# A change to a kernel

A Trainium2 kernel in raw Bass for eight cores. Each change is traced through the code before it is run; then its result is given, and at the end why.

## The inputs

From the reference program:

~~~python
kernel_name = 'mk_seq_postln_d1_jaxref_2048_223c92'
~~~

The reference program's inputs, by name, type and shape, before any split over the cores:

~~~text
L0_attn_x: float32 [4, 4096, 2048]
L0_attn_W_Q: float32 [2048, 1536]
L0_attn_W_K: float32 [2048, 1536]
L0_attn_W_V: float32 [2048, 1536]
L0_attn_W_O: float32 [1536, 2048]
L0_attn_FK0: float32 [1792, 32]
L0_attn_PK0: float32 [4, 8, 64]
L0_attn_FV0: float32 [1792, 32]
L0_attn_PV0: float32 [4, 8, 64]
L0_attn_FK1: float32 [1024, 64]
L0_attn_PK1: float32 [8, 8, 64]
L0_attn_FV1: float32 [1024, 64]
L0_attn_PV1: float32 [8, 8, 64]
L0_ffn_w_gate: float32 [2048, 8192]
L0_ffn_w_up: float32 [2048, 8192]
L0_ffn_w_down: float32 [8192, 2048]
~~~

## The kernel

This version passes the check below. Parts that the changes do not touch are left out, as marked.

~~~python
import numpy as np
import ml_dtypes
from collections import deque
from contextlib import ExitStack
import concourse.bass as bass
import concourse.mybir as mybir
from concourse.bass_utils import run_bass_kernel_spmd
F32 = mybir.dt.float32
BF16 = mybir.dt.bfloat16
U16 = mybir.dt.uint16
AF = mybir.ActivationFunctionType
ALU = mybir.AluOpType
D = 2048
T = 4096
NCK = 16
HPN = 12
FF = 8192
EPS = 1e-5
ORDER_A = (6, 7, 4, 5, 2, 3, 0, 1)
GA = []
for b_, L_ in enumerate(ORDER_A):
    if L_ % 2 == 0:
# ... lines 23 to 25 left out
NA = len(GA)
GA_OF = {g: n for n, g in enumerate(GA)}
UNITS = [(s, hp) for hp in range(6) for s in range(4)] + [(s, hp) for s in range(4) for hp in range(6, 12)]
UNIT_OF = {w: u for u, w in enumerate(UNITS)}
NU = len(UNITS)
FIRST = [0]
for s_, _ in UNITS:
    FIRST.append(FIRST[-1] + 8 * s_ + 5)
NSTEP = FIRST[-1]
STEP_UNIT = [u for u in range(NU) for _ in range(FIRST[u + 1] - FIRST[u])]
NTASK = 30
def task_of(u):
    return UNITS[u][1] if u < 24 else u - 18
def last_unit(a):
    return 4 * a + 3 if a < 6 else a + 18
def pieces(n):
    s = UNITS[STEP_UNIT[n]][0]
    j = n - FIRST[STEP_UNIT[n]]
    if j < 8 * s:
        return ((j, 0, 512, 0),)
    own, oth = 8 * s, 8 * s + 4
    return (((own, 0, 512, 0),), ((oth, 0, 512, 0),),
            ((own + 1, 128, 384, 0), (own + 3, 384, 128, 384)),
            ((oth + 1, 128, 384, 0), (oth + 3, 384, 128, 384)),
            ((own + 2, 256, 256, 0), (oth + 2, 256, 256, 256)))[j - 8 * s]
def diagonal(n):
    d = n - FIRST[STEP_UNIT[n] + 1] + 5
    return d if d >= 0 else None
MASKED = []
for n_ in range(NSTEP):
    MASKED.append((MASKED[-1] if n_ else 0) + (diagonal(n_) is not None))
def wo_in(fm):
    return 2 if fm < 2 else (6 if fm < 8 else HPN)
WO_OFF = [0, 2048, 4096, 5888, 7680, 9472] + [11264 + 1024 * i for i in range(6)]
def wo_col(ho, fm):
    return WO_OFF[ho] + 128 * fm - (0 if ho < 2 else (256 if ho < 6 else 1024))
def n_atoms(item):
    return {"Q": 16, "K": 16, "V": 16, "norm": 2, "wo": 0, "sum": 16, "ssq": 16}[item[0]] + (
        wo_in(item[2]) if item[0] == "wo" else 0)
LEAD = 100.0
def schedule(rate1=3.3, rate2=2.3, bonus=7.0):
# ... lines 67 to 81 left out
    def emit(*w):
        out.append(w)
    def try_obload():
        while obq:
            s = obq[0]
            last = UNIT_OF[(s, 11)] if s < 3 else UNIT_OF[(3, 10)]
            if ("norm", last) not in done or ("V", 7, 7) not in done or (s == 3 and ("wo", 1, 15) not in done):
                return
            obq.popleft()
            emit("obload", s)
            later.append((now[0] + 30, s))
    def finished(it):
        done.add(it)
        kind = it[0]
        if it == ("Q", 6, 5):
            emit("woload", 0)
        if kind in "QKV" and it[2] == (7 if kind == "V" else 5):
# ... lines 99 to 117 left out
        try_obload()
    def output(force=False):
        while later and (force or later[0][0] <= now[0]):
            s = later.popleft()[1]
            base.extend(("wo", s, fm) for fm in range(16 if s < 3 else 8))
            if s < 3:
                base.extend((("sum", s), ("ssq", s)))
    def start():
# ... lines 126 to 129 left out
        else:
            return False
        cur[1] = 0
        items.append(cur[0])
        if cur[0][0] == "sum":
            for fm in range(4):
                emit("sq", cur[0][1], fm)
        return True
    def pump(q):
        while q > 0:
# ... lines 140 to 153 left out
    def until(what):
        while what not in done:
            pump(1.0)
    def late(force=False):
        while apps and (force or apps[0][0] <= now[0]):
            w = apps.popleft()
            emit(*w[1:])
            if w[1:] == ("app", 0, 15):
                emit("xres", 2)
            if w[1:] == ("app", 1, 15):
                emit("xres", 3)
            if w[1:] == ("app", 2, 15):
                emit("x1store", 2)
    def row(force=False):
        while rows and (force or rows[0][0] <= now[0]) and (
                rows[0][1] == 0 or ("norm", rows[0][1] - 1) in done):
            u = rows.popleft()[1]
            emit("rows", u)
            norms.append((now[0] + 2, u))
    def load(a):
        if a >= 6:
            until(("V", 2 * UNITS[a + 18][0] + 1, 7))
        emit("load", a)
    def values(m):
# ... lines 178 to 181 left out
        if m == FIRST[u + 1] - 1:
            if u >= 3:
                while ("norm", u - 3) not in done:
                    row(True)
                    pump(1.0)
            emit("fo", u)
# ... lines 188 to 195 left out
    def mask(m):
        if diagonal(m) is not None:
            emit("mask", m)
    for n in range(0, NSTEP, 2):
# ... lines 200 to 211 left out
        if n:
            values(n - 2)
            values(n - 1)
    late(True)
    mask(NSTEP - 2)
    mask(NSTEP - 1)
    values(NSTEP - 2)
    values(NSTEP - 1)
    while ("wo", 3, 7) not in done:
        now[0] += 1
        row()
        output(True)
        pump(8.0)
        late(True)
    now[0] += 9
    row(True)
    now[0] += 9
    pump(2.0)
# ... lines 230 to 233 left out
    return out, items
SCHED, ITEMS = schedule()
ITEM_OF = {it: i for i, it in enumerate(ITEMS)}
def build_program():
    nc = bass.Bass("TRN2", target_bir_lowering=False)
    st = ExitStack()
    E = st.enter_context
    dt = nc.dram_tensor
    xb = dt("xb", [8, 128, 8192], F32, kind="ExternalInput").ap()
    w1q = dt("w1q", [128, 4608], F32, kind="ExternalInput").ap()
    w1k = dt("w1k", [128, 4608], F32, kind="ExternalInput").ap()
    w1v = dt("w1v", [128, 4608], F32, kind="ExternalInput").ap()
    w2q = dt("w2q", [128, 12288], F32, kind="ExternalInput").ap()
    w2k = dt("w2k", [128, 12288], F32, kind="ExternalInput").ap()
    w2v = dt("w2v", [128, 12288], F32, kind="ExternalInput").ap()
    wf = dt("wf", [128, 1920], F32, kind="ExternalInput").ap()
    pb0 = dt("pb0", [64, 256], F32, kind="ExternalInput").ap()
    pb1 = dt("pb1", [128, 512], F32, kind="ExternalInput").ap()
    wo = dt("wo", [128, 17408], F32, kind="ExternalInput").ap()
    wg = dt("wg", [64, 128, NCK * 128], F32, kind="ExternalInput").ap()
    wu = dt("wu", [64, 128, NCK * 128], F32, kind="ExternalInput").ap()
    wd = dt("wd", [16, 4, 128, 2048], F32, kind="ExternalInput").ap()
    msk = dt("msk", [128, 1536], BF16, kind="ExternalInput").ap()
    outT = dt("outT", [D, 2048], F32, kind="ExternalOutput").ap()
    kspill = dt("kspill", [HPN, 128, T], BF16, kind="Internal").ap()
    vspill = dt("vspill", [HPN, 128, 32 * 130], BF16, kind="Internal").ap()
    qspill = dt("qspill", [HPN, 128, 2048], BF16, kind="Internal").ap()
    ospill = dt("ospill", [4, HPN, 128, 512], BF16, kind="Internal").ap()
    x1spill = dt("x1spill", [128, 16384], BF16, kind="Internal").ap()
    NCOL = 104160
    ar = E(nc.sbuf_tensor("ar", [128, NCOL], BF16))
    def A(off, cols, r0=0, rows=128):
        return ar[r0:r0 + rows, off:off + cols]
    w2v_o, w2k_o, w2q_o = 0, 12288, 24576
    xblk_o, st_o, ST = 36864, 53248, 10304
    psk_o, psv_o, psq_o = 73856, 80000, 86240
    e_o, fo_o, osp_o, sm_o, rowb_o, msk_o = 89312, 94432, 97504, 99552, 101600, 102624
    w1q_o, w1k_o, w1v_o = st_o, st_o + 4608, st_o + 9216
    wf_o, pb0_o, pb1_o, cb_o = st_o + 13824, st_o + 15744, st_o + 16000, st_o + 16512
    wo_o, mom_o, sq_o, tmp1_o = 24576, 41984, 86240, 88288
    PSQ = (psq_o, e_o)
    OB = (0, 73856, 80000, 73856)
    XR = (45056, 16384)
    RC = 16384
    REG = (0, 16384, 32768, 63488, 79872)
    wring_o, NW = 53248, 5
    ab_o, s_o, mn_o = 49152, 96256, 98304
    sm32 = A(sm_o, 2048, rows=1).bitcast(F32)
    rowb = A(rowb_o, 1024, rows=1)
    mean1 = E(nc.sbuf_tensor("mean1", [128, 128], BF16))
    onesr = E(nc.sbuf_tensor("onesr", [1, 128], BF16))
    ps = E(nc.psum_tensor("ps", [128, 4096], F32))
    def bank(b, rows=128, cols=512, coff=0, r0=0):
        return ps[r0:r0 + rows, 512 * b + coff: 512 * b + coff + cols]
    def banks(b, n):
        return ps[:, b * 512:(b + n) * 512]
    S = lambda n: E(nc.semaphore(n))
    d_wq0, d_wq1, d_wf, d_wk, d_wv = S("d_wq0"), S("d_wq1"), S("d_wf"), S("d_wk"), S("d_wv")
    d_wt2, d_mk, d_wo = S("d_wt2"), S("d_mk"), S("d_wo")
    d_xp = [S("d_xp%d" % i) for i in range(3)]
    d_xb = [S("d_xb0"), S("d_xb1")]
    d_ks, d_vs, d_qs = [S("d_ks0"), S("d_ks1")], [S("d_vs0"), S("d_vs1")], [S("d_qs0"), S("d_qs1")]
    d_st = [S("d_st0"), S("d_st1")]
    d_os = [S("d_os%d" % i) for i in range(4)]
    d_ob, d_xr = [S("d_ob%d" % i) for i in range(4)], [S("d_xr0"), S("d_xr1")]
    d_w = [S("d_w%d" % i) for i in range(NW)]
    d_x1s = S("d_x1s")
    d_x1 = [S("d_x1%d" % i) for i in range(4)]
    d_so = [S("d_so0"), S("d_so1")]
    s_init, s_pg, s_ev = S("s_init"), S("s_pg"), S("s_ev")
    s_sc, s_exp, s_msk, s_av = S("s_sc"), S("s_exp"), S("s_msk"), S("s_av")
    s_fo, s_ln, s_rec = S("s_fo"), S("s_ln"), S("s_rec")
    s_sq, s_ssq, s_mm, s_rs, s_t1, s_app = S("s_sq"), S("s_ssq"), S("s_mm"), S("s_rs"), S("s_t1"), S("s_app")
    s_dv, s_pc, s_si, s_h, s_hs = S("s_dv"), S("s_pc"), S("s_si"), S("s_h"), S("s_hs")
    s_r2, s_q2, s_st2, s_mom, s_ml = S("s_r2"), S("s_q2"), S("s_st2"), S("s_mom"), S("s_ml")
    s_t2, s_ap2 = S("s_t2"), S("s_ap2")
    def f32(off, n):
        return A(off, 2 * n).bitcast(F32)
    def xblk(par):
        return A(xblk_o + par * 8192, 8192)
    def eslot(n):
        return A(e_o + (n % 5) * 1024, 1024)
    def fo(u):
        return A(fo_o + (u % 3) * 1024, 1024, rows=65)
    def kslot(a, kt, hd):
        return A(st_o + (a % 2) * ST + kt * 128, 128, r0=64 * hd, rows=64)
    def vslot(a, kt, hd):
        return A(st_o + (a % 2) * ST + 4096 + kt * 130 + 65 * hd, 65)
    def qslot(u, hd):
        a = task_of(u)
        return A(st_o + (a % 2) * ST + 8256 + (512 * UNITS[u][0] if a < 6 else 0), 512, r0=64 * hd, rows=64)
    def psv(slot):
        return A(psv_o + slot * 3120, 3120)
    def c_buf(b, i):
        return A(cb_o + (b % 2) * 1024 + 512 * i, 512, rows=64 if i == 0 else 128)
    def xres(s, fm):
        return A(XR[s % 2] + fm * 512, 512)
    def sqs(s, fm):
        return A(sq_o + (fm % 4) * 512, 512)
    def ev_item(it):
        return NA + ITEM_OF[it] + 1
    def o_count(k, upto):
        return sum(1 for u in range(upto + 1) if u % 4 == k)
    def w1(base, i, kc):
        return A(base + kc * 256 + i * 128, 128) if i < 2 else A(base + 512 + kc * 512 + (i - 2) * 128, 128)
    def pe_first(t):
        for n, (b, kind, i) in enumerate(GA):
            L = ORDER_A[b]
            x_ = xblk(b % 2)
            g = bank(n % 8)
            def xc(kc, c0=0, w=512):
                return x_[:, kc * 512 + c0: kc * 512 + c0 + w]
# ... lines 346 to 349 left out
            if kind == "Q":
# ... lines 351 to 357 left out
                for kc in range(nk):
                    mm = t.matmul(g, w1(w1q_o, i, kc), xc(kc), start=(kc == 0), stop=(kc == nk - 1))
            elif kind == "c":
                if b == 0 and i == 0:
# ... lines 362 to 364 left out
                for kc in range(lo, 16):
                    mm = t.matmul(bank(n % 8, rows=w), A(off + (kc - lo) * w, w), xc(kc),
                                  start=(kc == lo), stop=(kc == 15))
            elif kind == "K":
# ... lines 369 to 371 left out
                for kc in range(nk - 1):
                    t.matmul(g, w1(w1k_o, i, kc), xc(kc), start=(kc == 0), stop=False)
                if i < 2:
                    t.wait_ge(s_ev, GA_OF[(b, "c", 0)] + 1)
                    t.matmul(g, A(pb0_o + i * 128, 128, rows=32), c_buf(b, 0)[0:32, :], start=False, stop=False)
                else:
                    t.wait_ge(s_ev, GA_OF[(b, "c", 1)] + 1)
                    t.matmul(g, A(pb1_o + (i - 2) * 128, 128, rows=64), c_buf(b, 1)[0:64, :],
                             start=False, stop=False)
                mm = t.matmul(g, w1(w1k_o, i, nk - 1), xc(nk - 1), start=False, stop=True)
            else:
                if b == 0 and i == 0:
# ... lines 384 to 386 left out
                off = w1v_o + 512 * half
                g = bank(n % 8, cols=w)
                for kc in range(nk - 1):
                    t.matmul(g, xc(kc, ts * 128, 128), A(off + kc * w, w), start=(kc == 0), stop=False)
                if half == 0:
                    t.matmul(g, c_buf(b, 0)[32:64, ts * 128:(ts + 1) * 128], A(pb0_o, 256, r0=32, rows=32),
                             start=False, stop=False, tile_position=(32, 0))
                else:
                    t.matmul(g, c_buf(b, 1)[64:128, ts * 128:(ts + 1) * 128], A(pb1_o, 512, r0=64, rows=64),
                             start=False, stop=False, tile_position=(64, 0))
                mm = t.matmul(g, xc(nk - 1, ts * 128, 128), A(off + (nk - 1) * w, w), start=False, stop=True)
            mm.then_inc(s_pg, 1)
    def values_out(slot, ts, h0, nh):
        return psv(slot).rearrange("p (h t j x) -> p h t j x", h=6, t=4, j=2)[:, h0:h0 + nh, ts, :, 0:64]
    def values_in(b, nh):
        return bank(b, cols=128 * nh).rearrange("p (h j x) -> p h j x", h=nh, j=2)
    def dve_first(v):
        v.memset(mean1[:, :], 1.0 / 2048)
# ... lines 405 to 407 left out
        for n, (b, kind, i) in enumerate(GA):
            v.wait_ge(s_pg, n + 1)
            if kind == "Q":
                if i == 0 and b >= 4:
                    v.wait_ge(d_qs[b // 2 % 2], 16)
                ev = v.tensor_copy(A(PSQ[b // 2 % 2] + i * 512, 512), bank(n % 8))
            elif kind == "c":
                ev = v.tensor_copy(c_buf(b, i), bank(n % 8, rows=64 if i == 0 else 128))
            elif kind == "K":
                if i == 0 and b >= 2:
                    v.wait_ge(d_ks[b % 2], 16 * (b // 2))
                ev = v.tensor_copy(A(psk_o + (b % 2) * 3072 + i * 512, 512), bank(n % 8))
            else:
                if i == 0 and b >= 2:
                    v.wait_ge(d_vs[b % 2], 16 * (b // 2))
                h0, nh = (0, 2) if i % 2 == 0 else (2, 4)
                ev = v.tensor_copy(values_out(b % 2, i // 2, h0, nh), values_in(n % 8, nh))
            ev.then_inc(s_ev, 1)
    def store_k(sy, slot, L, h0):
        sy.dma_start(out=kspill[h0:h0 + 6, :, L * 512:(L + 1) * 512].rearrange("h p x -> p h x"),
                     in_=A(psk_o + slot * 3072, 3072).rearrange("p (h x) -> p h x", h=6)).then_inc(d_ks[slot], 16)
    def store_v(sy, slot, L, h0):
        sy.dma_start(out=vspill[h0:h0 + 6, :, L * 520:(L + 1) * 520].rearrange("h p x -> p h x"),
                     in_=psv(slot).rearrange("p (h x) -> p h x", h=6)).then_inc(d_vs[slot], 16)
    def store_q(sy, slot, s, h0):
        sy.dma_start(out=qspill[h0:h0 + 6, :, s * 512:(s + 1) * 512].rearrange("h p x -> p h x"),
                     in_=A(PSQ[slot], 3072).rearrange("p (h x) -> p h x", h=6)).then_inc(d_qs[slot], 16)
    def sp_first(sy):
        sy.dma_start(out=A(msk_o, 1536), in_=msk).then_inc(d_mk, 16)
        for b, L in enumerate(ORDER_A):
            if L % 2 == 0:
                sy.wait_ge(s_ev, GA_OF[(b, "Q", 5)] + 1)
                store_q(sy, b // 2 % 2, L // 2, 0)
            sy.wait_ge(s_ev, GA_OF[(b, "K", 5)] + 1)
            store_k(sy, b % 2, L, 0)
            sy.wait_ge(s_ev, GA_OF[(b, "V", 7)] + 1)
            store_v(sy, b % 2, L, 0)
    def pool_first(p):
        def xpart(L, par, c0, c1):
            return p.dma_start(out=xblk(par)[:, c0 * 512:c1 * 512], in_=xb[L, :, c0 * 512:c1 * 512])
        xpart(ORDER_A[0], 0, 0, 2).then_inc(d_xp[0], 16)
        p.dma_start(out=A(w1q_o, 512), in_=w1q[:, 0:512]).then_inc(d_wq0, 16)
        p.dma_start(out=A(w1q_o + 512, 4096), in_=w1q[:, 512:4608]).then_inc(d_wq1, 16)
        xpart(ORDER_A[0], 0, 2, 8).then_inc(d_xp[1], 16)
        xpart(ORDER_A[0], 0, 8, 16).then_inc(d_xp[2], 16)
        p.dma_start(out=A(wf_o, 1920), in_=wf).then_inc(d_wf, 16)
        p.dma_start(out=A(pb0_o, 256, rows=64), in_=pb0).then_inc(d_wf, 16)
        p.dma_start(out=A(pb1_o, 512), in_=pb1).then_inc(d_wf, 16)
        p.dma_start(out=A(w1k_o, 4608), in_=w1k).then_inc(d_wk, 16)
        p.dma_start(out=A(w1v_o, 4608), in_=w1v).then_inc(d_wv, 16)
        for b in range(1, 8):
            if b >= 2:
                p.wait_ge(s_pg, GA_OF[(b - 2, "V", 7)] + 1)
# ... lines 461 to 464 left out
    def pe_attention(t):
        t.wait_ge(s_ev, NA)
        t.wait_ge(d_wt2, 48)
        for what, *k in SCHED:
            if what == "sc":
                pe_scores(t, k[0])
            elif what == "av":
                pe_values(t, k[0])
            elif what == "atom":
                pe_atom(t, k[0], k[1])
    def pe_scores(t, n):
# ... lines 476 to 482 left out
        for pi, (kt, q0, w, c0) in enumerate(ps_):
            for hd in range(2):
                mm = t.matmul(bank(2 * (n % 2) + hd, cols=w, coff=c0), kslot(a, kt, hd),
                              qslot(u, hd)[:, q0:q0 + w], start=True, stop=True, tile_position=(64 * hd, 0))
        mm.then_inc(s_sc, 1)
    def pe_values(t, n):
        u = STEP_UNIT[n]
# ... lines 490 to 495 left out
        for hd in range(2):
            for pi, (kt, q0, w, c0) in enumerate(ps_):
                mm = t.matmul(bank(6 + hd, rows=65, cols=w, coff=q0), vslot(task_of(u), kt, hd),
                              eslot(n)[:, hd * 512 + c0: hd * 512 + c0 + w], start=(n == FIRST[u]),
                              stop=(n == FIRST[u + 1] - 1 and pi == len(ps_) - 1))
        mm.then_inc(s_av, 1)
    def pe_atom(t, gi, j):
        it = ITEMS[gi]
        kind, last = it[0], j == n_atoms(it) - 1
# ... lines 505 to 507 left out
        if kind in "QKV":
# ... lines 509 to 512 left out
            if kind == "V":
                ts, half = divmod(i, 2)
                w = 512 if half == 0 else 256
                mm = t.matmul(bank(b, cols=w), x_[:, j * 512 + ts * 128: j * 512 + (ts + 1) * 128],
                              A(w2v_o + j * 768 + 512 * half, w), start=(j == 0), stop=last)
            else:
                base = w2q_o if kind == "Q" else w2k_o
                mm = t.matmul(bank(b), A(base + j * 768 + i * 128, 128), x_[:, j * 512:(j + 1) * 512],
                              start=(j == 0), stop=last)
        elif kind == "norm":
            if j == 0:
                t.wait_ge(s_rec, it[1] + 1)
            mm = t.matmul(bank(b, rows=64, r0=64 * j), onesr[0:1, 0:64], rowb[0:1, 512 * j:512 * (j + 1)],
                          start=True, stop=True, tile_position=(0, 64 * j))
        elif kind == "wo":
            _, s, fm = it
# ... lines 529 to 531 left out
            if j == 11 and s == 3 and fm == 8:
                t.wait_ge(s_ev, ev_item(("norm", NU - 1)))
            mm = t.matmul(bank(b), A(wo_o + wo_col(j, fm), 128), A(OB[s] + j * 512, 512),
                          start=(j == 0), stop=last)
        elif kind == "sum":
            if j == 0:
                t.wait_ge(s_ev, ev_item(("wo", it[1], 15)))
            mm = t.matmul(bank(b), mean1[:, :], xres(it[1], j), start=(j == 0), stop=last)
        else:
            t.wait_ge(s_sq, 16 * it[1] + j + 1)
            mm = t.matmul(bank(b), mean1[:, :], sqs(it[1], j), start=(j == 0), stop=last)
            if not last:
                mm.then_inc(s_ssq, 1)
        if last:
            mm.then_inc(s_pg, 1)
    def act_attention(a):
        a.wait_ge(d_qs[1], 32)
        for what, *k in SCHED:
            if what == "exp":
                n = k[0]
                a.wait_ge(s_sc, n + 1)
                if n >= 5:
                    a.wait_ge(s_av, n - 4)
                a.activation(eslot(n), banks(2 * (n % 2), 2), AF.Exp, scale=0.125).then_inc(s_exp, 1)
            elif what == "rows":
                u = k[0]
                a.wait_ge(s_fo, u + 1)
                if u > 0:
                    a.wait_ge(s_rec, u)
                a.activation(sm32, A(fo_o + (u % 3) * 1024, 1024, r0=64, rows=1), AF.Ln).then_inc(s_ln, 1)
                a.wait_ge(s_ln, u + 1)
                if u > 0:
                    a.wait_ge(s_pg, ev_item(("norm", u - 1)))
                a.activation(rowb, sm32, AF.Exp, scale=-1.0).then_inc(s_rec, 1)
            elif what == "rstd":
                s = k[0]
                a.wait_ge(s_ev, ev_item(("ssq", s)))
                a.activation(f32(mom_o + 2048, 512), f32(mom_o + 1024, 512), AF.Ln).then_inc(s_rs, 1)
                a.wait_ge(s_rs, 2 * s + 1)
                a.activation(f32(mom_o + 2048, 512), f32(mom_o + 2048, 512), AF.Exp, scale=-0.5).then_inc(s_rs, 1)
    def dve_attention(v):
        v.wait_ge(d_mk, 16)
        for what, *k in SCHED:
            if what == "mask":
                dve_mask(v, k[0])
            elif what == "fo":
                u = k[0]
                v.wait_ge(s_av, FIRST[u + 1])
                if u >= 3:
                    v.wait_ge(s_ln, u - 2)
                    v.wait_ge(s_ev, ev_item(("norm", u - 3)))
                v.tensor_copy(fo(u), ps[0:65, 3072:4096]).then_inc(s_fo, 1)
            elif what == "evict":
                dve_evict(v, k[0])
            elif what == "sq":
                s, fm = k
                n = 16 * s + fm
                v.wait_ge(s_ev, ev_item(("wo", s, fm)))
                if n == 0:
                    v.wait_ge(d_qs[0], 16 * 6)
                if fm >= 4:
                    v.wait_ge(s_ssq, 15 * s + fm - 3)
                v.tensor_tensor(sqs(s, fm), xres(s, fm), xres(s, fm), ALU.mult).then_inc(s_sq, 1)
            elif what == "mr":
                s = k[0]
                v.wait_ge(s_rs, 2 * s + 2)
                v.tensor_tensor(f32(mom_o, 512), f32(mom_o, 512), f32(mom_o + 2048, 512), ALU.mult).then_inc(s_mm, 1)
            elif what == "app":
                dve_app(v, k[0], k[1])
    def dve_mask(v, n):
        d = diagonal(n)
        kind = (0, 1, 0, 1, 2)[d]
        es = eslot(n).rearrange("p (h c x) -> p h c x", h=2, c=4)
        mk = A(msk_o + kind * 512, 512).rearrange("p (h c x) -> p h c x", h=2, c=2)
        v.wait_ge(s_exp, n + 1)
        if d < 2:
            es, mk = es[:, :, 0, :], mk[:, :, 0, :]
        elif d < 4:
            es = es[:, :, 0:4:3, :]
        else:
            es = es[:, :, 0:4:2, :]
        v.tensor_tensor(es, es, mk, ALU.mult).then_inc(s_msk, 1)
    def dve_evict(v, gi):
        it = ITEMS[gi]
        kind, b = it[0], 4 + gi % 2
        v.wait_ge(s_pg, NA + gi + 1)
        if kind == "Q":
            if it[2] == 0:
                v.wait_ge(d_qs[0], 16 * (2 + it[1] // 2))
            ev = v.tensor_copy(A(psq_o + it[2] * 512, 512), bank(b))
        elif kind == "K":
            if it[2] == 0:
                v.wait_ge(d_ks[it[1] % 2], 16 * (4 + it[1] // 2))
            ev = v.tensor_copy(A(psk_o + (it[1] % 2) * 3072 + it[2] * 512, 512), bank(b))
        elif kind == "V":
            if it[2] == 0:
# ... lines 628 to 630 left out
        elif kind == "norm":
# ... lines 632 to 634 left out
            else:
                o = osp_o + (u % 4) * 512
                if u >= 4:
                    v.wait_ge(d_os[u % 4], 16 * (u // 4))
            v.tensor_tensor(A(o, 512, rows=64), fo(u)[0:64, 0:512], bank(b, rows=64), ALU.mult)
            ev = v.tensor_tensor(A(o, 512, r0=64, rows=64), fo(u)[0:64, 512:1024], bank(b, rows=64, r0=64), ALU.mult)
        elif kind == "wo":
            _, s, fm = it
            if fm == 0:
                v.wait_ge(d_xr[s % 2], 16 * (s // 2 + 1))
            ev = v.tensor_tensor(xres(s, fm), bank(b), xres(s, fm), ALU.add)
        elif kind == "sum":
            s = it[1]
            if s > 0:
                v.wait_ge(s_app, 16 * s)
            v.tensor_copy(f32(mom_o, 512), bank(b)).then_inc(s_ev, 1)
            v.wait_ge(s_ev, ev_item(it))
            v.tensor_tensor(f32(mom_o + 1024, 512), f32(mom_o, 512), f32(mom_o, 512), ALU.mult).then_inc(s_mm, 1)
            return
        else:
            v.wait_ge(s_mm, 2 * it[1] + 1)
            ev = v.scalar_tensor_tensor(f32(mom_o + 1024, 512), bank(b), EPS, f32(mom_o + 1024, 512),
                                        ALU.add, ALU.subtract)
        ev.then_inc(s_ev, 1)
    def dve_app(v, s, fm):
        n = 16 * s + fm
        tmp = f32(tmp1_o, 512)
        if fm == 0:
            v.wait_ge(s_mm, 2 * s + 2)
        if n > 0:
            v.wait_ge(s_app, n)
        v.tensor_tensor(tmp, xres(s, fm), f32(mom_o + 2048, 512), ALU.mult).then_inc(s_t1, 1)
        v.wait_ge(s_t1, n + 1)
        dst = A(REG[0] + fm * 1024 + s * 512, 512) if s < 2 else xres(s, fm)
        v.tensor_tensor(dst, tmp, f32(mom_o, 512), ALU.subtract).then_inc(s_app, 1)
    def store_x1(sy, s):
        sy.wait_ge(s_app, 16 * (s + 1))
        sy.dma_start(out=x1spill.rearrange("p (f t) -> p f t", f=16)[:, :, (s - 2) * 512:(s - 1) * 512],
                     in_=A(XR[s % 2], 8192).rearrange("p (f t) -> p f t", f=16)).then_inc(d_x1s, 16)
# ... lines 674 to 714 left out
        sy.dma_start(out=A(o, nt * 128), in_=kspill[hp, :, 0:nt * 128]).then_inc(d_st[a % 2], 16)
        sy.dma_start(out=A(o + 8256, nq), in_=qspill[hp, :, q0:q0 + nq]).then_inc(d_st[a % 2], 16)
        sy.dma_start(out=A(o + 4096, nt * 130), in_=vspill[hp, :, 0:nt * 130]).then_inc(d_st[a % 2], 16)
# ... lines 718 to 732 left out
        sy.dma_start(out=A(OB[s], 512 * nh).rearrange("p (h q) -> p h q", h=nh),
                     in_=ospill[s, 0:nh].rearrange("h p q -> p h q")).then_inc(d_ob[s], 16)
    def pool_attention(p):
# ... lines 736 to 751 left out
        p.wait_ge(s_av, FIRST[last_unit(NTASK - 2) + 1])
    def x1f(blk, fm):
        return A(REG[blk] + fm * 1024, 1024)
    def hslot(blk, k):
        region = ((2, 3, 4, 1), (2, 3, 4, 0))[blk][k // 16]
        return A(REG[region] + (k % 16) * 1024, 1024)
    def wslot(p_):
        return A(wring_o + (p_ % NW) * 2048, 2048)
    def sqb(fm):
        return A(ab_o + (fm % 2) * 1024, 1024)
    def quarters(blk, fm):
        return (3, 0, 1, 2) if blk == 0 and fm == 15 else (0, 1, 2, 3)
    def moments(blk):
        base = REG[4] if blk == 0 else s_o
        return [f32(base + 2048 * i, 1024) for i in range(3)]
    def ostage(blk, fm):
        base = REG[4] + 6144 if blk == 0 else ab_o
        return f32(base + 2048 * (fm % 2), 1024)
    def pe_ffn(t):
        for blk in range(2):
            for k in range(64):
                K, p = 64 * blk + k, 192 * blk + 2 * k
                b = 4 * (k % 2)
                for w in range(2):
                    t.wait_ge(d_w[(p + w) % NW], 16 * ((p + w) // NW + 1))
                    if blk == 1 and k < 2:
                        t.wait_ge(s_r2, 16) if k == 0 else t.wait_ge(s_mom, 3)
                    elif K >= 2:
                        t.wait_ge(s_si if w == 0 else s_h, K - 1)
# ... lines 781 to 786 left out
                    for kc in range(NCK):
                        if blk == 1 and k == 0 and w == 0 and kc % 4 == 0:
                            t.wait_ge(d_x1[kc // 4], 16)
                        for th in range(2):
                            mm = t.matmul(bank(b + 2 * w + th), wslot(p + w)[:, kc * 128:(kc + 1) * 128],
                                          x1f(blk, kc)[:, th * 512:(th + 1) * 512],
                                          start=(kc == 0), stop=(kc == NCK - 1))
                    mm.then_inc(s_pc, 1)
                if blk == 1 and k == 0:
                    pe_stats(t, 0, 15)
            for fm in range(16):
                b = 2 * (fm % 2)
                if fm == 0:
                    t.wait_ge(s_si, 64 * blk + 63)
                elif fm == 1:
                    t.wait_ge(s_h, 64 * blk + 64)
                    t.wait_ge(s_si, 64 * blk + 64)
                else:
                    t.wait_ge(s_r2, 16 * blk + fm - 1)
                for j, q in enumerate(quarters(blk, fm)):
                    p = 192 * blk + 128 + 4 * fm + j
                    t.wait_ge(d_w[p % NW], 16 * (p // NW + 1))
                    for kk in range(16):
                        k = 16 * q + kk
                        if fm == 0 and kk % 4 == 0:
                            t.wait_ge(s_hs, 16 * blk + k // 4 + 1)
                        for th in range(2):
                            mm = t.matmul(bank(b + th), wslot(p)[:, kk * 128:(kk + 1) * 128],
                                          hslot(blk, k)[:, th * 512:(th + 1) * 512],
                                          start=(j == 0 and kk == 0), stop=(j == 3 and kk == 15))
                    mm.then_inc(s_pc, 1)
                if fm > 0:
                    pe_stats(t, blk, fm - 1)
        pe_stats(t, 1, 15)
    def pe_stats(t, blk, fm):
        t.wait_ge(s_q2, 16 * blk + fm + 1)
        sq = sqb(fm)
        for i, src in enumerate((x1f(blk, fm), sq)):
            for th in range(2):
                mm = t.matmul(bank(4 + 2 * i + th), mean1[:, :], src[:, th * 512:(th + 1) * 512],
                              start=(fm == 0), stop=(fm == 15))
        mm.then_inc(s_st2, 1)
    def act_ffn(a):
        for blk in range(2):
            for k in range(64):
                K, p = 64 * blk + k, 192 * blk + 2 * k
                a.wait_ge(s_pc, p + 1)
                if K >= 2:
                    a.wait_ge(s_h, K - 1)
                a.activation(A(s_o + (k % 2) * 1024, 1024), banks(4 * (k % 2), 2),
                             AF.Silu).then_inc(s_si, 1)
                if blk == 1 and k == 0:
                    act_moments(a, 0)
        act_moments(a, 1)
    def act_moments(a, blk):
        m_, v_, r_ = moments(blk)
        a.wait_ge(s_mom, 4 * blk + 3)
        a.activation(r_, v_, AF.Ln).then_inc(s_ml, 1)
        a.wait_ge(s_ml, 2 * blk + 1)
        a.activation(r_, r_, AF.Exp, scale=-0.5).then_inc(s_ml, 1)
    def dve_moments(v, blk):
        m_, v_, r_ = moments(blk)
        v.wait_ge(s_st2, 16 * (blk + 1))
        v.tensor_copy(m_, banks(4, 2)).then_inc(s_mom, 1)
        v.wait_ge(s_mom, 4 * blk + 1)
        v.tensor_tensor(v_, m_, m_, ALU.mult).then_inc(s_mom, 1)
        v.wait_ge(s_mom, 4 * blk + 2)
        v.scalar_tensor_tensor(v_, banks(6, 2), EPS, v_, ALU.add, ALU.subtract).then_inc(s_mom, 1)
        v.wait_ge(s_ml, 2 * blk + 2)
        v.tensor_tensor(m_, m_, r_, ALU.mult).then_inc(s_mom, 1)
        v.wait_ge(s_mom, 4 * blk + 4)
    def dve_apply(v, blk, fm):
        m_, v_, r_ = moments(blk)
        n = 16 * blk + fm
        xf, o = x1f(blk, fm), ostage(blk, fm)
        if n >= 2:
            v.wait_ge(d_so[fm % 2], 16 * (n // 2))
        v.tensor_tensor(o, xf, r_, ALU.mult).then_inc(s_t2, 1)
        v.wait_ge(s_t2, n + 1)
        v.tensor_tensor(o, o, m_, ALU.subtract).then_inc(s_ap2, 1)
    def dve_ffn(v, dv):
        for blk in range(2):
            for k in range(64):
                K, p = 64 * blk + k, 192 * blk + 2 * k
                i = k % 4
                if blk == 1 and k == 0:
                    dve_sums(v, 0, 15)
                if blk == 0 and k < 3:
                    for fm in range(*((0, 8), (8, 12), (12, 16))[k]):
                        dve_app(v, 3, fm)
                if blk == 0 and k == 3:
                    v.wait_ge(s_app, 64)
                    v.wait_ge(d_x1s, 16)
                v.wait_ge(s_si, K + 1)
                v.wait_ge(s_pc, p + 2)
                if blk == 1 and k == 32:
                    v.wait_ge(d_so[0], 128)
                    v.wait_ge(d_so[1], 128)
                if k == 48:
                    v.wait_ge(s_ap2, 16) if blk == 1 else v.wait_ge(d_x1s, 32)
                v.tensor_tensor(hslot(blk, k), banks(4 * (k % 2) + 2, 2), A(s_o + (k % 2) * 1024, 1024),
                                ALU.mult).then_inc(s_h, 1)
                if blk == 1 and k == 0:
                    dve_moments(v, 0)
                if blk == 1 and 2 <= k < 18:
                    dve_apply(v, 0, k - 2)
                if i < 3:
                    continue
# ... lines 895 to 906 left out
                    v.tensor_tensor(o, x, y, op).then_inc(s_dv, 1)
                    dv += 1
                v.wait_ge(s_dv, dv - 2)
                v.tensor_tensor(m1, m1, m2, ALU.min).then_inc(s_dv, 1)
                v.wait_ge(s_dv, dv)
                v.tensor_tensor(n1, n1, n2, ALU.max).then_inc(s_dv, 1)
                dv += 2
                v.wait_ge(s_dv, dv)
                v.tensor_tensor(m1, m1, n1, ALU.max).then_inc(s_dv, 1)
                dv += 1
                v.wait_ge(s_dv, dv)
                for j in range(4):
                    v.tensor_tensor(ab[j], ab[j], m1, ALU.is_ge).then_inc(s_dv, 1)
                    dv += 1
                for j in range(4):
                    v.wait_ge(s_dv, dv - 3 + j)
                    mul = v.tensor_tensor(h[j], ab[j], h[j], ALU.mult)
                mul.then_inc(s_hs, 1)
            for fm in range(16):
                v.wait_ge(s_pc, 192 * blk + 128 + 4 * (fm + 1))
                v.tensor_tensor(x1f(blk, fm), banks(2 * (fm % 2), 2), x1f(blk, fm), ALU.add).then_inc(s_r2, 1)
                if blk == 1 or fm < 15:
                    dve_sums(v, blk, fm)
        dve_moments(v, 1)
        for fm in range(16):
            dve_apply(v, 1, fm)
    def dve_sums(v, blk, fm):
        n = 16 * blk + fm
        v.wait_ge(s_r2, n + 1)
        if n >= 2:
            v.wait_ge(s_st2, n - 1)
        if fm == 0:
            v.wait_ge(s_hs, 16 * (blk + 1))
        v.tensor_tensor(sqb(fm), x1f(blk, fm), x1f(blk, fm), ALU.mult).then_inc(s_q2, 1)
    def sp_ffn(sy):
        store_x1(sy, 3)
        sy.wait_ge(d_x1s, 32)
        sy.wait_ge(s_pc, 192 - 3)
        for i in range(4):
            sy.dma_start(out=A(REG[1] + i * 4096, 4096), in_=x1spill[:, i * 4096:(i + 1) * 4096]).then_inc(d_x1[i], 16)
        for blk in range(2):
            for fm in range(16):
                sy.wait_ge(s_ap2, 16 * blk + fm + 1)
                sy.dma_start(out=outT[fm * 128:(fm + 1) * 128, blk * 1024:(blk + 1) * 1024],
                             in_=ostage(blk, fm)).then_inc(d_so[fm % 2], 16)
        sy.wait_ge(d_so[0], 16 * 16)
        sy.wait_ge(d_so[1], 16 * 16)
    def pool_ffn(g):
        for blk in range(2):
            for j in range(192):
                p = 192 * blk + j
                if j < 128:
                    src = (wg, wu)[j % 2][j // 2]
                else:
                    fm, q = divmod(j - 128, 4)
                    src = wd[fm, quarters(blk, fm)[q]]
                if p >= NW:
                    g.wait_ge(s_pc, p - NW + 1)
                g.dma_start(out=wslot(p), in_=src).then_inc(d_w[p % NW], 16)
    with nc.Block() as block:
        @block.tensor
        def _(t):
            pe_first(t)
            pe_attention(t)
            pe_ffn(t)
        @block.vector
        def _(v):
            dve_first(v)
            dve_attention(v)
            dve_ffn(v, 0)
        @block.scalar
        def _(a):
            act_attention(a)
            act_ffn(a)
        @block.sync
        def _(sy):
            sp_first(sy)
            sp_attention(sy)
            sp_ffn(sy)
        @block.gpsimd
        def _(p):
            pool_first(p)
            pool_attention(p)
            pool_ffn(p)
    return nc, st
_PERM = None
def _perm():
    global _PERM
    if _PERM is None:
        p = np.arange(FF)
        _PERM = 4 * (p % 2048) + (p // 2048)
    return _PERM
def _wtiles(w):
    r = w.reshape(NCK, 128, 64, 128).transpose(2, 1, 0, 3).reshape(64, 128, NCK * 128)
    return np.ascontiguousarray(r[_fill()])
def _fill():
    k = np.arange(64)
    return k // 4 + 16 * (k % 4)
def _wdown(w):
    r = w.reshape(64, 128, 16, 128)[_fill()].reshape(4, 16, 128, 16, 128)
    return np.ascontiguousarray(r.transpose(3, 0, 2, 1, 4).reshape(16, 4, 128, 2048))
def _blockdiag(P):
    nh, r, dk = P.shape
    out = np.zeros((nh * r, nh * dk), np.float32)
    for h in range(nh):
        out[h * r:(h + 1) * r, h * dk:(h + 1) * dk] = P[h]
    return out
def _masks(parity):
    tri = (np.arange(128)[:, None] <= np.arange(128)[None, :]).astype(np.float32)
    oth = np.full((128, 128), float(parity), np.float32)
    out = np.zeros((128, 3, 2, 2, 128), np.float32)
    for kind, (m0, m1) in enumerate(((tri, tri), (oth, oth), (tri, oth))):
        out[:, kind, :, 0] = m0[:, None]
        out[:, kind, :, 1] = m1[:, None]
    return out.reshape(128, 1536).astype(ml_dtypes.bfloat16)
def _chunks(w):
    c = w.shape[0] // 128
    return w.reshape(c, 128, -1).transpose(1, 0, 2).reshape(128, -1)
def _tier01(w):
    return np.ascontiguousarray(np.concatenate([_chunks(w[:256, :256]), _chunks(w[:1024, 256:768])], 1))
def _tier2(w):
    return np.ascontiguousarray(_chunks(w[:, 768:]))
def _tiles(parity):
    out = []
    for g in range(4):
        own = [2 * (4 * g + i) + parity for i in range(4)]
        out += own + [2 * (4 * g + i) + 1 - parity for i in range(4)]
    return out
_CACHE = {}
def prep_inputs(L0_attn_x, L0_attn_W_Q, L0_attn_W_K, L0_attn_W_V, L0_attn_W_O,
                L0_attn_FK0, L0_attn_PK0, L0_attn_FV0, L0_attn_PV0,
                L0_attn_FK1, L0_attn_PK1, L0_attn_FV1, L0_attn_PV1,
                L0_ffn_w_gate, L0_ffn_w_up, L0_ffn_w_down):
    n = lambda a: np.asarray(a, np.float32)
    x = n(L0_attn_x)
    perm = _perm()
    wf = np.concatenate([_chunks(np.concatenate([n(L0_attn_FK0), n(L0_attn_FV0)], 1)),
                         _chunks(np.concatenate([n(L0_attn_FK1), n(L0_attn_FV1)], 1))], 1)
    w = n(L0_attn_W_O)
    wo = np.concatenate([w[128 * h:128 * (h + 1), (0 if h < 2 else (256 if h < 6 else 1024)):]
                         for h in range(HPN)], 1)
    shared = dict(
        w1q=_tier01(n(L0_attn_W_Q)), w1k=_tier01(n(L0_attn_W_K)), w1v=_tier01(n(L0_attn_W_V)),
        w2q=_tier2(n(L0_attn_W_Q)), w2k=_tier2(n(L0_attn_W_K)), w2v=_tier2(n(L0_attn_W_V)),
        wf=np.ascontiguousarray(wf),
        pb0=np.concatenate([_blockdiag(n(L0_attn_PK0)), _blockdiag(n(L0_attn_PV0))], 0),
        pb1=np.concatenate([_blockdiag(n(L0_attn_PK1)), _blockdiag(n(L0_attn_PV1))], 0),
        wo=np.ascontiguousarray(wo),
        wg=_wtiles(n(L0_ffn_w_gate)[:, perm]),
        wu=_wtiles(n(L0_ffn_w_up)[:, perm]),
        wd=_wdown(n(L0_ffn_w_down)[perm, :]),
    )
    in_maps = []
    for c in range(8):
        b, par = c // 2, c % 2
        xt = x[b].reshape(32, 128, D)[_tiles(par)].reshape(8, 512, NCK, 128)
        in_maps.append(dict(shared, xb=np.ascontiguousarray(xt.transpose(0, 3, 2, 1)).reshape(8, 128, 8192),
                            msk=_masks(par)))
    return in_maps
def kernel(**inputs):
    in_maps = prep_inputs(**inputs)
    if "nc" not in _CACHE:
        nc, st = build_program()
        _CACHE["nc"] = nc
        _CACHE["st"] = st
    res = run_bass_kernel_spmd(_CACHE["nc"], in_maps, core_ids=list(range(8)))
    return assemble(res.results)
def assemble(results):
    out = np.empty((4, 32, 128, D), np.float32)
    for c in range(8):
        o = np.asarray(results[c]["outT"])
        out[c // 2, c % 2::2] = o.T.reshape(16, 128, D)
    return out.reshape(4, T, D)
~~~

## The check

Each version is built for the chip and then run in the instruction-level simulator with its race detector on. The run must end, and the outputs must be finite and agree with the reference within bounds. A version can fail by a data race, a semaphore race, a deadlock, NaN or inf, wrong values, a read of memory that it has not written, or a refusal by the build. The simulator fills memory that was never written with NaN and refuses most reads of bytes that still belong to an earlier tile.

## Change 1, to the kernel above

~~~diff
--- before.py
+++ after.py
@@ -254,6 +254,7 @@
     wu = dt("wu", [64, 128, NCK * 128], F32, kind="ExternalInput").ap()
     wd = dt("wd", [16, 4, 128, 2048], F32, kind="ExternalInput").ap()
     msk = dt("msk", [128, 1536], BF16, kind="ExternalInput").ap()
+    eyes = dt("eyes", [128, 256], BF16, kind="ExternalInput").ap()
     outT = dt("outT", [D, 2048], F32, kind="ExternalOutput").ap()
     kspill = dt("kspill", [HPN, 128, T], BF16, kind="Internal").ap()
     vspill = dt("vspill", [HPN, 128, 32 * 130], BF16, kind="Internal").ap()
@@ -282,6 +283,7 @@
     rowb = A(rowb_o, 1024, rows=1)
     mean1 = E(nc.sbuf_tensor("mean1", [128, 128], BF16))
     onesr = E(nc.sbuf_tensor("onesr", [1, 128], BF16))
+    eye = E(nc.sbuf_tensor("eye", [128, 256], BF16))
     ps = E(nc.psum_tensor("ps", [128, 4096], F32))
     def bank(b, rows=128, cols=512, coff=0, r0=0):
         return ps[r0:r0 + rows, 512 * b + coff: 512 * b + coff + cols]
@@ -300,13 +302,14 @@
     d_x1s = S("d_x1s")
     d_x1 = [S("d_x1%d" % i) for i in range(4)]
     d_so = [S("d_so0"), S("d_so1")]
+    d_sl = [S("d_sl%d" % i) for i in range(4)]
     s_init, s_pg, s_ev = S("s_init"), S("s_pg"), S("s_ev")
     s_sc, s_exp, s_msk, s_av = S("s_sc"), S("s_exp"), S("s_msk"), S("s_av")
     s_fo, s_ln, s_rec = S("s_fo"), S("s_ln"), S("s_rec")
     s_sq, s_ssq, s_mm, s_rs, s_t1, s_app = S("s_sq"), S("s_ssq"), S("s_mm"), S("s_rs"), S("s_t1"), S("s_app")
     s_dv, s_pc, s_si, s_h, s_hs = S("s_dv"), S("s_pc"), S("s_si"), S("s_h"), S("s_hs")
     s_r2, s_q2, s_st2, s_mom, s_ml = S("s_r2"), S("s_q2"), S("s_st2"), S("s_mom"), S("s_ml")
-    s_t2, s_ap2 = S("s_t2"), S("s_ap2")
+    s_t2, s_ap2, s_hl, s_xm = S("s_t2"), S("s_ap2"), S("s_hl"), S("s_xm")
     def f32(off, n):
         return A(off, 2 * n).bitcast(F32)
     def xblk(par):
@@ -434,6 +437,7 @@
                      in_=A(PSQ[slot], 3072).rearrange("p (h x) -> p h x", h=6)).then_inc(d_qs[slot], 16)
     def sp_first(sy):
         sy.dma_start(out=A(msk_o, 1536), in_=msk).then_inc(d_mk, 16)
+        sy.dma_start(out=eye[:, :], in_=eyes).then_inc(d_mk, 16)
         for b, L in enumerate(ORDER_A):
             if L % 2 == 0:
                 sy.wait_ge(s_ev, GA_OF[(b, "Q", 5)] + 1)
@@ -570,7 +574,7 @@
                 a.wait_ge(s_rs, 2 * s + 1)
                 a.activation(f32(mom_o + 2048, 512), f32(mom_o + 2048, 512), AF.Exp, scale=-0.5).then_inc(s_rs, 1)
     def dve_attention(v):
-        v.wait_ge(d_mk, 16)
+        v.wait_ge(d_mk, 32)
         for what, *k in SCHED:
             if what == "mask":
                 dve_mask(v, k[0])
@@ -818,6 +822,7 @@
                 if fm > 0:
                     pe_stats(t, blk, fm - 1)
         pe_stats(t, 1, 15)
+        pe_last(t)
     def pe_stats(t, blk, fm):
         t.wait_ge(s_q2, 16 * blk + fm + 1)
         sq = sqb(fm)
@@ -837,7 +842,7 @@
                              AF.Silu).then_inc(s_si, 1)
                 if blk == 1 and k == 0:
                     act_moments(a, 0)
-        act_moments(a, 1)
+        act_moments_last(a)
     def act_moments(a, blk):
         m_, v_, r_ = moments(blk)
         a.wait_ge(s_mom, 4 * blk + 3)
@@ -855,6 +860,47 @@
         v.wait_ge(s_ml, 2 * blk + 2)
         v.tensor_tensor(m_, m_, r_, ALU.mult).then_inc(s_mom, 1)
         v.wait_ge(s_mom, 4 * blk + 4)
+    def olast(fm):
+        return f32(REG[4] + 2048 * (fm % 4), 1024)
+    def mean_part(i):
+        return A(REG[3] + 1024 * i, 1024)
+    LASTB = (0, 2, 6, 4)
+    def pe_last(t):
+        for fm in range(16):
+            b = LASTB[fm % 4]
+            if fm == 0:
+                t.wait_ge(s_hl, 2)
+            if fm == 2:
+                t.wait_ge(s_mom, 5)
+            if fm >= 4:
+                t.wait_ge(s_ap2, 16 + fm - 3)
+            for th in range(2):
+                cols = slice(th * 512, (th + 1) * 512)
+                t.matmul(bank(b + th), eye[:, 0:128], x1f(1, fm)[:, cols], start=True, stop=False)
+                t.matmul(bank(b + th), eye[:, 128:256], mean_part(0)[:, cols], start=False, stop=False)
+                mm = t.matmul(bank(b + th), eye[:, 128:256], mean_part(1)[:, cols], start=False, stop=True)
+            mm.then_inc(s_xm, 1)
+    def act_moments_last(a):
+        m_, v_, r_ = moments(1)
+        a.wait_ge(s_st2, 32)
+        a.activation(v_, banks(4, 2), AF.Square).then_inc(s_ml, 1)
+        a.wait_ge(s_mom, 5)
+        a.activation(r_, v_, AF.Ln).then_inc(s_ml, 1)
+        a.wait_ge(s_ml, 4)
+        a.activation(r_, r_, AF.Exp, scale=-0.5).then_inc(s_ml, 1)
+    def dve_last(v):
+        m_, v_, r_ = moments(1)
+        v.wait_ge(s_ml, 3)
+        v.scalar_tensor_tensor(v_, banks(6, 2), EPS, v_, ALU.add, ALU.subtract).then_inc(s_mom, 1)
+        v.tensor_copy(mean_part(0), banks(4, 2)).then_inc(s_hl, 1)
+        v.wait_ge(s_hl, 1)
+        v.tensor_tensor(mean_part(1), banks(4, 2), mean_part(0), ALU.subtract).then_inc(s_hl, 1)
+        v.wait_ge(s_ml, 5)
+        for fm in range(16):
+            if fm >= 4:
+                v.wait_ge(d_sl[fm % 4], 16 * (fm // 4))
+            v.wait_ge(s_xm, fm + 1)
+            v.tensor_tensor(olast(fm), banks(LASTB[fm % 4], 2), r_, ALU.mult).then_inc(s_ap2, 1)
     def dve_apply(v, blk, fm):
         m_, v_, r_ = moments(blk)
         n = 16 * blk + fm
@@ -927,9 +973,7 @@
                 v.tensor_tensor(x1f(blk, fm), banks(2 * (fm % 2), 2), x1f(blk, fm), ALU.add).then_inc(s_r2, 1)
                 if blk == 1 or fm < 15:
                     dve_sums(v, blk, fm)
-        dve_moments(v, 1)
-        for fm in range(16):
-            dve_apply(v, 1, fm)
+        dve_last(v)
     def dve_sums(v, blk, fm):
         n = 16 * blk + fm
         v.wait_ge(s_r2, n + 1)
@@ -944,13 +988,16 @@
         sy.wait_ge(s_pc, 192 - 3)
         for i in range(4):
             sy.dma_start(out=A(REG[1] + i * 4096, 4096), in_=x1spill[:, i * 4096:(i + 1) * 4096]).then_inc(d_x1[i], 16)
-        for blk in range(2):
-            for fm in range(16):
-                sy.wait_ge(s_ap2, 16 * blk + fm + 1)
-                sy.dma_start(out=outT[fm * 128:(fm + 1) * 128, blk * 1024:(blk + 1) * 1024],
-                             in_=ostage(blk, fm)).then_inc(d_so[fm % 2], 16)
-        sy.wait_ge(d_so[0], 16 * 16)
-        sy.wait_ge(d_so[1], 16 * 16)
+        for fm in range(16):
+            sy.wait_ge(s_ap2, fm + 1)
+            sy.dma_start(out=outT[fm * 128:(fm + 1) * 128, 0:1024], in_=ostage(0, fm)).then_inc(d_so[fm % 2], 16)
+        for fm in range(16):
+            sy.wait_ge(s_ap2, 16 + fm + 1)
+            sy.dma_start(out=outT[fm * 128:(fm + 1) * 128, 1024:2048], in_=olast(fm)).then_inc(d_sl[fm % 4], 16)
+        for i in range(2):
+            sy.wait_ge(d_so[i], 16 * 8)
+        for i in range(4):
+            sy.wait_ge(d_sl[i], 16 * 4)
     def pool_ffn(g):
         for blk in range(2):
             for j in range(192):
@@ -1045,7 +1092,9 @@
     w = n(L0_attn_W_O)
     wo = np.concatenate([w[128 * h:128 * (h + 1), (0 if h < 2 else (256 if h < 6 else 1024)):]
                          for h in range(HPN)], 1)
+    eyes = np.concatenate([np.eye(128), np.full((128, 128), -1 / 128)], 1)
     shared = dict(
+        eyes=eyes.astype(ml_dtypes.bfloat16),
         w1q=_tier01(n(L0_attn_W_Q)), w1k=_tier01(n(L0_attn_W_K)), w1v=_tier01(n(L0_attn_W_V)),
         w2q=_tier2(n(L0_attn_W_Q)), w2k=_tier2(n(L0_attn_W_K)), w2v=_tier2(n(L0_attn_W_V)),
         wf=np.ascontiguousarray(wf),
~~~

### Trace

1. Inventory, in diff order.
   - Names: DRAM input `eyes` [128,256] BF16; SBUF tensor `eye` of the same shape; semaphores `d_sl[0..3]`, `s_hl`, `s_xm`.
   - `sp_first`: a second DMA raising `d_mk`. `dve_attention`: its wait goes from 16 to 32.
   - `pe_ffn`: `pe_last(t)` added after `pe_stats(t, 1, 15)`. `act_ffn`: `act_moments_last` replaces `act_moments(a, 1)`.
   - New functions: `olast` (REG[4], four slots), `mean_part` (REG[3], two slots), `LASTB` (PSUM pairs 0-1, 2-3, 6-7, 4-5), `pe_last`, `act_moments_last`, `dve_last`.
   - `dve_ffn`: `dve_last(v)` replaces `dve_moments(v, 1)` and sixteen `dve_apply(v, 1, fm)`.
   - `sp_ffn`: the stores are split, with block 1 on `d_sl`; end waits are 128 on `d_so` and 64 on `d_sl`. Host: `eyes` is built and shared.

2. Space. `ar` takes 104160 × 2 = 208320 bytes per partition, `mean1` 256, `onesr` 256, `eye` 512: 209344. The Trainium skill (SBUF) gives about 208 KiB usable, so about 3500 bytes remain. Semaphores: 47 on the DMA side and 30 others, 77 against the 256 on the core, of which some are reserved. Both fit.

3. Who writes `eye` before PE reads it? The DMA `out=eye[:, :], in_=eyes` does. DVE waits `d_mk` for 32, the full total of two DMAs, so neither partial completion can satisfy it. PE's first read follows `t.wait_ge(s_hl, 2)`, raised by DVE long after that wait. The host gives the identity in columns 0:128 and -1/128 in 128:256; both are exact in bf16. Key and shape match the declaration.

4. Semaphore values after block 0. `dve_moments(v, 0)` leaves `s_mom` = 4, `act_moments(a, 0)` leaves `s_ml` = 2, and sixteen block-0 applies leave `s_ap2` = 16. In the tail, Square makes `s_ml` 3, `scalar_tensor_tensor` makes `s_mom` 5, Ln makes `s_ml` 4 and Exp 5. The waits are 3 on DVE, 5 on ACT and on PE for `s_mom`, 4 on ACT, 5 on DVE. Each semaphore has one incrementing engine. The counts agree.

5. Can the tail deadlock? DVE at `s_ml` 3 needs ACT at `s_st2` 32, which needs `pe_stats(t, 1, 15)`, which needs `s_q2` 32 from the last `dve_sums`, issued before `dve_last`. PE at `s_hl` 2 needs only DVE work that follows `s_ml` 3. ACT Ln needs `s_mom` 5, raised before DVE waits for 5. No cycle there.

6. Is ACT's new write of `v_` safe? `moments(1)` puts m_ at 96256, v_ at 98304, r_ at 100352 up to 102400. `mn_o` is also 98304, scratch of the min/max selection. Part of that selection is left out, but the printed end has `v.wait_ge(s_dv, dv)` after the last combining operation, and the masks reading `m1` are covered by the `s_dv` waits before the multiplies. Those precede `s_q2` 32, which reaches ACT through PE and `s_st2` 32. The S slots end at 98304, so v_ does not touch them. Closed by `a.wait_ge(s_st2, 32)`.

7. PSUM during the moments. ACT squares banks 4-5 once PE statistics are complete; DVE holds at `v.wait_ge(s_ml, 3)`, so ACT and DVE do not meet in that pair. DVE then reads 6-7, then 4-5 twice. Each DVE instruction has at most one PSUM tensor input. ACT's Ln and Exp work in SBUF only. PE starts no new bank until `s_hl` 2, which also implies Square is done.

8. `mean_part` occupies 63488..65536. The weight ring ends at 53248 + 5 × 2048 = 63488, so there is no overlap. These bytes are h slots 16 and 17 of block 1, last read by the down-projection matmuls. PE matmuls complete in program order by the Trainium skill (TensorE), and the statistics matmul raising `s_st2` to 32 comes after them; DVE reaches its write through `s_ml` 3. The subtraction reads part 0 only after `v.wait_ge(s_hl, 1)`. PE reads both after 2.

9. `pe_last`, by trips.
   - fm 0: banks 0-1, last read by the add for fm 14. fm 1: banks 2-3, last read by the add for fm 15. `dve_sums` waited `s_r2` 32 before raising `s_q2`, so both reads ended before `s_hl` 2.
   - fm 2: banks 6-7, freed by `s_mom` 5. fm 3: banks 4-5, freed by `s_hl` 2.
   - fm 4: waits `s_ap2` 17, meaning trip 0's multiply has read banks 0-1. fm 9 waits 22, covering trip 5 in banks 2-3. fm 15 waits 28, covering trip 11 in banks 4-5.
   Each bank has its own start/stop group of three matmuls, 512 fp32 wide, with bf16 operands. No other group is open in it.

10. Values. The first product gives x itself. The other two sum 128 equal partition copies of each mean part times -1/128, giving minus the high and the low part. DVE multiplies by r_. Variance is E[x²] + EPS − mean², as before, with Square supplying mean². The low part keeps precision that one bf16 mean would lose. Does x have its final value? x1f(1, 15) was added before `s_r2` 32, ordered as in step 9.

11. `olast` covers 79872..88064. It overlaps h slots of block 1, last read by down-projection matmuls; DVE writes only after `s_xm` 1, later on PE. It also overlaps `ostage(0, ·)` from 86016; the block-0 stores were drained at k = 32 by `v.wait_ge(d_so[0], 128)` and its twin. Eight stores per parity make exactly 128, matching SP's end wait.

12. Output ring. Trip 4 waits `d_sl[0]` 16, trip 9 `d_sl[1]` 32, trip 15 `d_sl[3]` 48: each the full count of the slot's earlier stores. One slot has one store in flight, so no partial counts mix. SP stores fm after `s_ap2` 17+fm. The final 64 is four stores per slot. SP's first loop needs only 16, already reached, so trip 4 cannot be starved. The column halves of `outT` are disjoint.

13. Removed waits. `s_t2` and the block-1 `d_so` waits went with the two-step apply; `olast` is now written by one instruction, with r_ protected by `v.wait_ge(s_ml, 5)`. No printed line waits for a block-1 count of these. Left-out lines do not decide any of these orders.

14. Weighing. No fault was found in space, legality, counts, ordering or arithmetic. The riskiest new access is `pe_last` reusing statistics banks 4-7 while ACT and DVE still consume them; `t.wait_ge(s_hl, 2)` closes it, with `s_ap2` 16 + fm − 3 closing later reuse. The forecast is that the version passes.

Verdict before the run: it passes the check (chance of passing: 90 in 100).

### Result

The version passed the check. It also gave the right result on a Trainium2 chip.

## Why change 1 passed

A near version failed with a data race:

~~~text
PsumBankConflict: PSUM bank conflict (core 0): DVE READ(ps) and the earlier Activation READ(ps) both use PSUM bank 4, partitions 0-31, and nothing orders them: the earlier instruction is Activation instruction #1051 and engine DVE is only synchronized with Activation instructions through #1050.
Prior Instruction I-30522 : ACT Activation out=[dt.float32@ar_set+49152:[[52080, 128], [1, 1024]]] in=[dt.float32@ps_set+2048:[[4096, 128], [1, 1024]], 0, 1, 0] func=ActivationFunctionType.Square  update:S[s_ml]++1
Current Instruction I-27337 : DVE TensorCopy out=[dt.bfloat16@ar_set+63488:[[104160, 128], [1, 1024]]] in=[dt.float32@ps_set+2048:[[4096, 128], [1, 1024]]]  update:S[s_hl]++1
~~~

From that version to this one:

~~~diff
--- before.py
+++ after.py
@@ -891,8 +891,7 @@
     def dve_last(v):
         m_, v_, r_ = moments(1)
-        v.wait_ge(s_st2, 32)
-        v.tensor_copy(mean_part(0), banks(4, 2)).then_inc(s_hl, 1)
         v.wait_ge(s_ml, 3)
         v.scalar_tensor_tensor(v_, banks(6, 2), EPS, v_, ALU.add, ALU.subtract).then_inc(s_mom, 1)
+        v.tensor_copy(mean_part(0), banks(4, 2)).then_inc(s_hl, 1)
         v.wait_ge(s_hl, 1)
         v.tensor_tensor(mean_part(1), banks(4, 2), mean_part(0), ALU.subtract).then_inc(s_hl, 1)
~~~

The tightest place is the sharing of banks 4 and 5 at the end of block 1. ACT squares the mean with `a.activation(v_, banks(4, 2), AF.Square).then_inc(s_ml, 1)`, and DVE copies the same banks into `mean_part(0)`.

In the near version DVE's copy stood behind `v.wait_ge(s_st2, 32)` only. ACT's Square waits for that same count, so both engines were released by PE's last statistics matmul and nothing ordered one against the other. The message names that pair: Activation I-30522, the Square, and DVE I-27337, the copy to column 63488, both reading bank 4, with DVE synchronized only through #1050 while the Square is #1051.

That both accesses are reads does not excuse them. The Trainium skill (PSUM) says two engines on one bank and quadrant collide, reads against reads included.

This version moves the copy below `v.wait_ge(s_ml, 3)`. Block 0 leaves `s_ml` at 2, so 3 is the Square's own completion increment. DVE's queue then puts the variance step and both bank 4-5 reads after it. ACT's remaining Ln and Exp work on SBUF, and PE overwrites nothing before `t.wait_ge(s_hl, 2)`, so no later meeting is left. The simulator pass and the separate chip result agree.

The trace in hindsight. The forecast was right. Step 7 decided it: DVE "holds at `v.wait_ge(s_ml, 3)`", the line whose position separates the two versions. Step 4's count of `s_ml` (2 after block 0, then 3, 4, 5) supports it. Step 14 ranked PE's reuse of banks 4-7 as riskiest, while the near version broke at DVE's read beside ACT's, which step 7 had already closed. Step 6 rested partly on the left-out part of the min/max selection; the pass agrees with its reading, as does the end of that selection that is printed.

To carry over. When a statistics tail is split so that ACT and DVE both read one PSUM bank, check that one engine waits for the other's completion count; a shared wait on the producing matmul does not order two readers.
